# A change to a kernel

A Trainium2 kernel in raw Bass. Each change is traced through the code before it is run; then its result is given, and at the end why.

## The inputs

From the reference program:

~~~python
kernel_name = 'mk_gnn_resnorm_d2_gnn_r32_424d79'
~~~

The reference program's inputs, by name, type and shape:

~~~text
x: float32 [3125, 128]
src: int32 [100000]
dst: int32 [100000]
edge_type_9: int32 [100000]
L0_gnn_W_msg: float32 [128, 128]
L0_gnn_b_msg: float32 [128]
L0_gnn_edge_embed: float32 [9, 128]
L0_gnn_W_ih: float32 [384, 128]
L0_gnn_W_hh: float32 [384, 128]
L0_gnn_b_ih: float32 [384]
L0_gnn_b_hh: float32 [384]
L1_gnn_w_self1: float32 [128, 256]
L1_gnn_w_neigh1: float32 [128, 256]
L1_gnn_b1: float32 [256]
L1_gnn_w_self2: float32 [256, 128]
L1_gnn_w_neigh2: float32 [256, 128]
L1_gnn_b2: float32 [128]
~~~

## The kernel

This version passes the check below. Parts that the changes do not touch are left out, as marked.

~~~python
import concourse.bass as bass
from concourse import mybir
from contextlib import ExitStack
N, E, F, H2, NTYPE = 3125, 100000, 128, 256, 9
P = 128
TILES = -(-N // P)
LAST = N - (TILES - 1) * P
LASTW = 64
DW = (TILES - 1) * P + LASTW
CHUNKS = -(-E // P)
FULL = E // P
TAIL = E - FULL * P
U = 6
V = U // 2
SHARES = ((0, 1, 2), (3, 4, 5), (6, 7))
LEAST = len(SHARES)
assert CHUNKS < 1 << 10 and -(-CHUNKS // U) < 1 << 8 and TILES * -(-CHUNKS // U) < 1 << 12
LAG = 3
DIVIDE = -(-(1 << 16) // U)
assert all(n * DIVIDE >> 16 == n // U for n in range(CHUNKS + U)) and (CHUNKS + U) * DIVIDE < 1 << 24
CP = CHUNKS + LEAST * U
DIGITS, GROUPS, BITS = 8, 3, 3
MAIN = GROUPS * P
assert DIGITS * BITS <= 24 and DIGITS * GROUPS == TILES - 1
SPAN = MAIN + (LAST + -LAST % 4)
TURNED = MAIN + P
PLANES = TURNED + (DIGITS - 1) * MAIN
PAD_DST = 4000
CENTER = N // 2
NC = TILES // 4
PARTS = 3
CUTS = {"early": (0, 14, 22, TILES), "p1": (0, 7, 12, TILES), "p2": (0, 9, 18, TILES)}
SCRATCH = 2048
def graph_kernel(nc, x, xT, dst_c, dst_t, src_c, src_t, typ_c, typ_t, wmsgT, bmsg, embed, wihT, whhT,
                 bgate, wself1, wneigh1, b1, wself2, wneigh2, b2, x1_dram, y_dram, res_dram, out):
    fp32, bf16, fp16 = mybir.dt.float32, mybir.dt.bfloat16, mybir.dt.float16
    i32, u32 = mybir.dt.int32, mybir.dt.uint32
    ALU, ACT, AX = mybir.AluOpType, mybir.ActivationFunctionType, mybir.AxisListType
    SIZE = {fp32: 4, i32: 4, u32: 4, bf16: 2, fp16: 2}
    ds = bass.ds
    ctx = ExitStack()
    top = [nc.sbuf_base + (-nc.sbuf_base) % 32]
    def nbytes(shape, dt):
        n = SIZE[dt]
        for s in shape[1:]:
            n *= s
        return n + (-n) % 32
    def place(region, name, shape, dt):
        t = nc.alloc_sbuf_tensor_at(name, shape, dt, offset=region[0])
        region[0] += nbytes(shape, dt)
        return t
    def region(size):
        at = top[0]
        top[0] += size + (-size) % 32
        return at
    def sb(name, shape, dt):
        return place(top, name, shape, dt)
    part_bytes = TILES * PARTS * F * 2
    AT_at = region(TILES * DW * 2)
    AT = place([AT_at], "AT", [P, TILES, DW], bf16)
    A_at, B_at, W_at = region(part_bytes), region(part_bytes), region(CP * NTYPE * 2 + TURNED * 4 + 64)
    r = [A_at]
    digits = place(r, "digits", [P, PLANES], i32)
    packedT = place(r, "packedT", [P, TURNED], i32)
    D = place(r, "D", [P, U, P], bf16)
    D_one = place(r, "D_one", [P, U, P], bf16)
    bmsg_b, emb_s = (place(r, n, [NTYPE, F], fp32) for n in ("bmsg_b", "emb_s"))
    assert r[0] <= A_at + part_bytes
    r = [A_at]
    raw_dst, raw_src, raw_typ = (place(r, n, [P, CP], i32) for n in ("raw_dst", "raw_src", "raw_typ"))
    first_i = place(r, "first_i", [TILES, CHUNKS], i32)
    last_i = place(r, "last_i", [TILES, CHUNKS], i32)
    r = [AT_at]
    src_high = place(r, "src_high", [P, CP], i32)
    src_low = place(r, "src_low", [P, CP], i32)
    src_digit = place(r, "src_digit", [P, CP], i32)
    src_w = place(r, "src_w", [P, CP], fp32)
    src_wi = place(r, "src_wi", [P, CP], fp32)
    passed = place(r, "passed", [TILES, CHUNKS], bf16)
    r = [B_at]
    dst2 = place(r, "dst2", [P, CP, 2], fp16)
    w2 = place(r, "w2", [P, CP, 2], bf16)
    col4 = place(r, "col4", [P, CP, 4], fp16)
    S = place(r, "S", [P, U, SPAN], bf16)
    assert r[0] <= B_at + part_bytes
    r = [W_at]
    T = place(r, "T", [P, CP, NTYPE], bf16)
    packed = place(r, "packed", [P, TURNED], fp32)
    x1p = place([A_at], "x1p", [P, TILES, PARTS, F], bf16)
    xp = place([B_at], "xp", [P, TILES, PARTS, F], bf16)
    xstage = place([W_at], "xstage", [P, TILES, F], fp32)
    slot = [place([W_at + 2048 * k], f"slot{k}", [P, 512], fp32) for k in range(8)]
    assert W_at + 8 * 2048 <= top[0]
    iota_h = sb("iota_h", [P, SPAN], fp16)
    tile_off = sb("tile_off", [P, TILES + 1], fp32)
    iota_t = sb("iota_t", [P, 2, P], fp16)
    zero = sb("zero", [P, P], bf16)
    Cn = sb("Cn", [P, 4 * (NC + 1), NTYPE], fp32)
    c_stage = sb("c_stage", [P, 4, NTYPE], fp32)
    count = sb("count", [P, TILES, DIGITS], fp32)
    ident = sb("ident", [P, P], fp32)
    ones = sb("ones", [P, P], fp32)
    before = sb("before", [TILES, TILES], fp32)
    thr = sb("thr", [TILES, 2], fp32)
    tcol = sb("tcol", [TILES, 8], fp32)
    tcol_i = sb("tcol_i", [TILES, 2], i32)
    table = sb("table", [1, 3 * 32], i32)
    shifted = sb("shifted", [1, 2 * 32], i32)
    entries = sb("entries", [1, 32], i32)
    verdict = sb("verdict", [P, 1], fp32)
    flag = sb("flag", [1, 4], fp32)
    flag_i = sb("flag_i", [1, 4], i32)
    ideg = sb("ideg", [P, TILES], fp32)
    wmsg_s = sb("wmsg_s", [F, F], fp32)
    wih_s = sb("wih_s", [F, 3, F], fp32)
    whh_s = sb("whh_s", [F, 3, F], fp32)
    ws1 = sb("ws1", [F, 2, F], fp32)
    wn1 = sb("wn1", [F, 2, F], fp32)
    ws2 = sb("ws2", [F, 2, F], fp32)
# ... lines 120 to 133 left out
    g_onehot = place(r, "g_onehot", [P, TILES * P], fp32)
    g_src = place(r, "g_src", [P, CP], i32)
    g_dst_i = place(r, "g_dst_i", [P, CP], i32)
    g_typ_i = place(r, "g_typ_i", [P, CP], i32)
    g_dst = place(r, "g_dst", [P, CP], fp32)
    g_typ = place(r, "g_typ", [P, CP], fp32)
    g_idx = place(r, "g_idx", [P, 1], i32)
    g_rows = place(r, "g_rows", [P, F], fp32)
# ... lines 142 to 144 left out
    with ctx:
        PS = ctx.enter_context(nc.psum_tensor("PS", [P, 8, 512], fp32))
        sems = {}
        def sem(name):
            if name not in sems:
                sems[name] = ctx.enter_context(nc.semaphore(name))
            return sems[name]
# ... lines 152 to 159 left out
        def tile_entry(eng, t):
            entry = eng.value_load(entries[0:1, ds(t, 1)], min_val=0, max_val=(1 << 30) - 1)
            lo = (entry & 1023).with_bounds(min_val=0, max_val=CHUNKS - 1)
            nb = ((entry >> 10) & 255).with_bounds(min_val=LEAST, max_val=-(-CHUNKS // U))
            st = (entry >> 18).with_bounds(min_val=0, max_val=TILES * -(-CHUNKS // U))
            return lo, nb, st
        def settle(eng, name):
            eng.sem_inc(sem(name), 1)
        def by_twos(q, start, end):
            return q.with_bounds(min_val=start, max_val=end - 2 + (end - start) % 2)
        def first_chunk(lo, i):
            return (lo + i * U).with_bounds(min_val=0, max_val=CP - U)
        def is_general(eng):
            return eng.value_load(flag_i[0:1, 0:1], min_val=0, max_val=1)
        def general_rows(dve, v, general):
            def call(n):
                with dve.If(general):
                    if n == 0:
                        dve.wait_ge(sem("g_edges_in"), 96)
                        v.tensor_copy(g_dst[:, :], g_dst_i[:, :])
                        v.tensor_scalar(g_typ[:, :], g_typ_i[:, :], 0.0, float(NTYPE - 1), ALU.max, ALU.min).then_inc(sem("g_start"), 1)
                    else:
                        dve.wait_ge(sem("g_copied"), n)
                        v.memset(flag[:, 2:3], 0.0).then_inc(sem("g_start"), 1)
                    dve.wait_ge(sem("g_start"), n + 1)
                    with dve.Fori(0, CHUNKS) as c:
                        dve.wait_ge(sem("g_used"), c + n * CHUNKS)
                        v.tensor_scalar(g_onehot[:, :], g_iota[:, :], g_dst[:, ds(c, 1)], None, ALU.is_equal).then_inc(sem("g_onehot_set"), 1)
                        if n == 0:
                            v.tensor_scalar(g_rows[:, 0:NTYPE], g_iota[:, 0:NTYPE], g_typ[:, ds(c, 1)], None, ALU.is_equal).then_inc(sem("g_types_set"), 1)
                        else:
                            v.tensor_copy(g_idx[:, :], g_src[:, ds(c, 1)]).then_inc(sem("g_idx_set"), 1)
                with dve.Else():
                    dve.nop()
            return call
        def plane(f):
            return (TURNED + (f - 1) * MAIN, MAIN) if f else (0, TURNED)
        block = ctx.enter_context(nc.Block())
        def is_general_after_flag(eng):
            eng.wait_ge(sem("flag_set"), 1)
            return is_general(eng)
        @block.sync
        def _(sp):
            sp.wait_ge(sem("pads_set"), 1)
            for name, ti, m, t in (("dst_in", raw_dst, dst_c, dst_t), ("src_in", raw_src, src_c, src_t),
                                   ("typ_in", raw_typ, typ_c, typ_t)):
                sp.dma_start(ti[:, 0:FULL], m).then_inc(sem(name), 16)
# ... lines 207 to 225 left out
            def pass1(q, w, cols, rows):
                if not isinstance(q, int) or q > 0:
                    sp.wait_ge(sem("p1_y"), q)
                sp.dma_start(slot[2][:, 0:cols], xT[:, ds(q * 512, cols)]).then_inc(sem("p1_xT_in"), 16)
                sp.wait_ge(sem("p1_x1"), q + 1)
                if rows == P:
                    sp.dma_start(x1_dram[ds(q * 512, 512), :].rearrange("(t p) f -> p t f", p=P),
                                 slot[5][:, :].rearrange("p (t f) -> p t f", f=F)).then_inc(sem("p1_x1_out"), 16)
                else:
                    sp.dma_start(x1_dram[ds(q * 512, LASTW), :], slot[5][0:LASTW, 0:F]).then_inc(sem("p1_x1_out"), 16)
            sp.wait_ge(sem("x_split"), NC + 1)
            with sp.Fori(0, NC) as q:
# ... lines 238 to 240 left out
            def rows_dma(dram, sl, q, last, store, name):
                if last:
                    at, tile_rows = dram[ds(q * 512, LASTW), :], sl[0:LASTW, 0:F]
                else:
                    at = dram[ds(q * 512, 512), :].rearrange("(t p) f -> p t f", p=P)
                    tile_rows = sl[:, :].rearrange("p (t f) -> p t f", f=F)
                to, of = (at, tile_rows) if store else (tile_rows, at)
                sp.dma_start(to, of).then_inc(sem(name), 16)
            def pass2_store(q, last):
                sp.wait_ge(sem("p2_yf"), q + 1)
                rows_dma(y_dram, slot[4], q, last, True, "p2_y_out")
                sp.wait_ge(sem("p2_res"), q + 1)
                rows_dma(res_dram, slot[5], q, last, True, "p2_res_out")
# ... lines 254 to 265 left out
            def rows_in(q, par, last=False):
                if not isinstance(q, int) or q >= 2:
                    sp.wait_ge(sem("p3_sum"), 3 * (q - 1))
                rows_dma(res_dram, slot[par], q, last, False, f"p3_in{par}")
                rows_dma(x1_dram, slot[2 + par], q, last, False, f"p3_in{par}")
            def rows_out(q, par):
                sp.wait_ge(sem("p3_out"), q + 1)
                rows_dma(out, slot[6 + par], q, False, True, f"p3_stored{par}")
            sp.wait_ge(sem("p2_done"), 1)
            rows_in(0, 0)
            rows_in(1, 1)
            with sp.Fori(0, NC - 2, 2) as q:
                q = by_twos(q, 0, NC - 2)
                rows_in(q + 2, 0)
                rows_out(q, 0)
                rows_in(q + 3, 1)
                rows_out(q + 1, 1)
            rows_in(NC, 0, last=True)
            rows_out(NC - 2, 0)
            rows_out(NC - 1, 1)
            sp.wait_ge(sem("p3_out"), NC + 1)
            sp.dma_start(out[NC * 512:N, :], slot[6][0:LAST, 0:F]).then_inc(sem("p3_stored0"), 16)
            sp.wait_ge(sem("p3_stored0"), 16 * (NC // 2 + 1))
            sp.wait_ge(sem("p3_stored1"), 16 * (NC // 2))
        @block.gpsimd
        def _(pool):
            g = nc.gpsimd
            g.memset(raw_dst[:, FULL:CP], PAD_DST)
            g.memset(raw_src[:, FULL:CP], 0)
            g.memset(raw_typ[:, FULL:CP], 0).then_inc(sem("pads_set"), 1)
            g.iota(iota_h[:, :], pattern=[[1, SPAN]], base=0, channel_multiplier=0, allow_small_or_imprecise_dtypes=True)
            g.iota(tile_off[:, :], pattern=[[P, TILES + 1]], base=-CENTER, channel_multiplier=0, allow_small_or_imprecise_dtypes=True)
            g.iota(thr[:, :], pattern=[[P, 2]], base=0, channel_multiplier=P, allow_small_or_imprecise_dtypes=True)
            g.memset(zero[:, :], 0.0)
            g.memset(ones[:, :], 1.0)
            g.memset(eps[:, :], 1e-5)
            g.memset(Cn[:, TILES:, :], 0.0)
            g.memset(before[:, :], 1.0)
            g.memset(ident[:, :], 0.0).then_inc(sem("filled"), 1)
            pool.wait_ge(sem("filled"), 1)
            g.affine_select(out=before[:, :], in_=before[:, :], compare_op=ALU.is_gt, fill=0.0,
                            base=0, pattern=[[1, TILES]], channel_multiplier=-1)
            g.affine_select(out=ident[:, :], in_=ident[:, :], compare_op=ALU.not_equal, fill=1.0,
                            base=0, pattern=[[-1, P]], channel_multiplier=1).then_inc(sem("consts"), 1)
            def tile_iota(t, par):
                g.tensor_tensor(iota_t[:, par, :], iota_h[:, 0:P], tile_off[:, ds(t, 1)].to_broadcast([P, P]), ALU.add).then_inc(sem("iota_t_set"), 1)
            g.memset(packed[:, SPAN:], 0.0)
            tile_iota(0, 0)
            tile_iota(1, 1)
            pool.wait_ge(sem("entries_set"), 1)
            with pool.Fori(1, TILES, 2) as t:
                t = by_twos(t, 1, TILES)
                for n in range(2):
                    if n == 0:
                        _, _, st = tile_entry(pool, t)
                        pool.wait_ge(sem("D_one_set"), st * 2)
                        tile_iota(t + 1, 0)
                    else:
                        _, _, st = tile_entry(pool, t + 1)
                        pool.wait_ge(sem("D_one_set"), st * 2)
                        tile_iota(t + 2, 1)
            pool.wait_ge(sem("tiles_summed"), TILES)
            g.memset(xp[:, TILES - 1, :, :], 0.0).then_inc(sem("xp_zeroed"), 1)
            pool.wait_ge(sem("digits_stored"), (TILES + 1) * DIGITS)
            g.memset(x1p[:, TILES - 1, :, :], 0.0).then_inc(sem("x1p_zeroed"), 1)
            general = is_general_after_flag(pool)
            with pool.If(general):
                pool.wait_ge(sem("early_sums"), 1)
                g.memset(g_dst_i[:, FULL:CP], PAD_DST)
                g.memset(g_src[:, FULL:CP], 0)
                g.memset(g_typ_i[:, FULL:CP], 0)
                g.memset(g_sum[:, TILES:, :], 0.0)
                g.iota(g_iota[:, :], pattern=[[1, TILES * P]], base=0, channel_multiplier=0,
                       allow_small_or_imprecise_dtypes=True).then_inc(sem("g_pads_set"), 1)
            with pool.Else():
                pool.nop()
            def gather(call, table_dram):
                with pool.If(general):
                    with pool.Fori(0, CHUNKS) as c:
                        pool.wait_ge(sem("g_idx_set"), c + (call - 1) * CHUNKS + 1)
                        settle(pool, "pool_settled")
                        g.indirect_dma_start(g_rows[:, :], None, table_dram,
                                             bass.IndirectOffsetOnAxis(ap=g_idx[:, 0:1].bitcast(u32), axis=0)).then_inc(sem("g_rows_in"), 16)
                with pool.Else():
                    pool.nop()
            def low_parts(name, target, q, last):
                rows, k = (LASTW, 1) if last else (P, 4)
                full = slot[5 if name == "p1" else 4][0:rows, 0:k * F].rearrange("p (t f) -> p t f", f=F)
                rest = slot[6 if name == "p1" else 7][0:rows, 0:k * F].rearrange("p (t f) -> p t f", f=F)
                hi, mid, low = (target[0:rows, ds(4 * q, k), n, :] for n in range(PARTS))
                pool.wait_ge(sem(f"{name}_hi"), q + 1)
                g.tensor_tensor(rest, full, hi, ALU.subtract).then_inc(sem(f"{name}_rest"), 1)
                pool.wait_ge(sem(f"{name}_mid"), q + 1)
                g.tensor_tensor(low, rest, mid, ALU.subtract).then_inc(sem(f"{name}_low"), 1)
# ... lines 360 to 377 left out
        def _(dve):
            v = nc.vector
            chain = [0]
            def then(ins):
                chain[0] += 1
                ins.then_inc(sem("dve_chain"), 1)
                dve.wait_ge(sem("dve_chain"), chain[0])
            dve.wait_ge(sem("ends_in"), 48)
            dve.wait_ge(sem("consts"), 1)
            then(v.tensor_scalar(passed[:, :], first_i[:, :], thr[:, 1:2], None, ALU.is_lt, ALU.add, accum_out=tcol[:, 0:1]))
            then(v.tensor_scalar(passed[:, 0:FULL], last_i[:, 0:FULL], thr[:, 0:1], None, ALU.is_lt, ALU.add, accum_out=tcol[:, 1:2]))
            then(v.tensor_scalar(tcol[:, 2:3], tcol[:, 1:2], float(CHUNKS - 1), None, ALU.min))
            then(v.tensor_tensor(tcol[:, 3:4], tcol[:, 0:1], tcol[:, 2:3], ALU.subtract))
            then(v.tensor_scalar(tcol[:, 4:5], tcol[:, 3:4], float((LEAST - 1) * U + 1), float(U - 1), ALU.max, ALU.add))
            then(v.tensor_scalar(tcol[:, 6:7], tcol[:, 4:5], float(DIVIDE), None, ALU.mult))
            then(v.tensor_copy(tcol_i[:, 0:1], tcol[:, 6:7]))
            then(v.tensor_scalar(tcol_i[:, 1:2], tcol_i[:, 0:1], 16, None, ALU.logical_shift_right))
            v.tensor_copy(tcol[:, 5:6], tcol_i[:, 1:2]).then_inc(sem("tile_columns"), 1)
            dve.wait_ge(sem("table_rows"), 1)
            then(v.tensor_copy(table[:, :].rearrange("a (n t) -> a n t", n=3)[:, :, 0:TILES],
                               PS[0:1, 6, 0:96].rearrange("a (n t) -> a n t", n=3)[:, :, 0:TILES]))
            v.tensor_scalar(shifted[:, 0:TILES], table[:, 32:32 + TILES], 10, None, ALU.logical_shift_left)
            then(v.tensor_scalar(shifted[:, 32:32 + TILES], table[:, 64:64 + TILES], 18, None, ALU.logical_shift_left))
            then(v.tensor_tensor(shifted[:, 0:TILES], shifted[:, 0:TILES], shifted[:, 32:32 + TILES], ALU.bitwise_or))
            v.tensor_tensor(entries[:, 0:TILES], table[:, 0:TILES], shifted[:, 0:TILES], ALU.bitwise_or)
            dve.wait_ge(sem("dst_in"), 32)
            v.tensor_scalar(dst2[:, :, :], raw_dst[:, :].unsqueeze(2).to_broadcast([P, CP, 2]), float(-CENTER), None, ALU.add).then_inc(sem("entries_set"), 1)
            dve.wait_ge(sem("src_in"), 32)
            v.tensor_scalar(src_high[:, :], raw_src[:, :], 10, 7, ALU.logical_shift_right, ALU.logical_shift_left)
            v.tensor_scalar(src_low[:, :], raw_src[:, :], P - 1, None, ALU.bitwise_and)
            then(v.tensor_scalar(src_digit[:, :], raw_src[:, :], 7, DIGITS - 1, ALU.logical_shift_right, ALU.bitwise_and))
            v.tensor_tensor(col4[:, :, :], src_high[:, :].unsqueeze(2).to_broadcast([P, CP, 4]), src_low[:, :].unsqueeze(2).to_broadcast([P, CP, 4]), ALU.add)
            v.tensor_scalar(src_w[:, :].bitcast(i32), src_digit[:, :], float(BITS << 23), float(127 << 23), ALU.mult, ALU.add)
            then(v.tensor_scalar(src_wi[:, :].bitcast(i32), src_digit[:, :], float(-(BITS << 23)), float(127 << 23), ALU.mult, ALU.add))
            v.tensor_copy(w2[:, :, :], src_w[:, :].unsqueeze(2).to_broadcast([P, CP, 2]))
            dve.wait_ge(sem("weights_in"), 16 * len(weights))
            v.tensor_tensor(rz_b[:, :], gate_b[:, 0:2], gate_b[:, 3:5], ALU.add)
            v.tensor_tensor(emb_b[:, :], emb_s[:, :], bmsg_b[:, :], ALU.add)
            dve.wait_ge(sem("typ_in"), 32)
            for k in range(NTYPE):
                compare = ALU.is_le if k == 0 else ALU.is_ge if k == NTYPE - 1 else ALU.is_equal
                ins = v.scalar_tensor_tensor(out=T[:, :, k], in0=raw_typ[:, :], scalar=float(k), in1=src_wi[:, :], op0=compare, op1=ALU.mult)
            ins.then_inc(sem("edges_set"), 1)
            dve.wait_ge(sem("edges_set"), 1)
            def take_digits(t, some):
                dve.wait_ge(sem("packedT_in"), t + 1)
                for f in some:
                    dve.wait_ge(sem("digits_stored"), t * DIGITS + (f + 1))
                    at, n = plane(f)
                    v.tensor_scalar(digits[:, at:at + n], packedT[:, 0:n], BITS * f, (1 << BITS) - 1, ALU.logical_shift_right,
                                    ALU.bitwise_and).then_inc(sem("digits_taken"), 1)
            def one_hots(c0, k, par, between_halves=lambda: None):
                for h in range(2):
                    if h == 1:
                        between_halves()
                    half, chunks = slice(h * V, h * V + V), ds(c0 + h * V, V)
                    dve.wait_ge(sem("items_done"), k * U + V * (h + 1))
                    v.tensor_tensor(D_one[:, half, :].rearrange("p u (a b) -> p u a b", b=2),
                                    iota_t[:, par, :].rearrange("p (a b) -> p a b", b=2).unsqueeze(1).to_broadcast([P, V, P // 2, 2]),
                                    dst2[:, chunks, :].unsqueeze(2).to_broadcast([P, V, P // 2, 2]), ALU.is_equal).then_inc(sem("D_one_set"), 1)
                    v.tensor_tensor(S[:, half, :].rearrange("p u (a b) -> p u a b", b=4),
                                    iota_h[:, 0:SPAN].rearrange("p (a b) -> p a b", b=4).unsqueeze(1).to_broadcast([P, V, SPAN // 4, 4]),
                                    col4[:, chunks, :].unsqueeze(2).to_broadcast([P, V, SPAN // 4, 4]), ALU.is_equal).then_inc(sem("S_set"), 1)
                    dve.wait_ge(sem("D_one_set"), k * 2 + (h + 1))
                    v.tensor_tensor(D[:, half, :].rearrange("p u (a b) -> p u a b", b=2),
                                    D_one[:, half, :].rearrange("p u (a b) -> p u a b", b=2),
                                    w2[:, chunks, :].unsqueeze(2).to_broadcast([P, V, P // 2, 2]), ALU.mult).then_inc(sem("D_set"), 1)
            def edge_rows(t, par, between):
                lo, nb, st = tile_entry(dve, t)
                dve.wait_ge(sem("iota_t_set"), t + 1)
                for i in range(LEAST - 1):
                    one_hots(first_chunk(lo, i), st + i, par, lambda: between(i))
                between(LEAST - 1)
                with dve.Fori(LEAST - 1, nb) as i:
                    one_hots(first_chunk(lo, i), st + i, par)
            for t in range(LAG):
                edge_rows(t, t % 2, lambda i: None)
            with dve.Fori(LAG, TILES, 2) as t:
                t = by_twos(t, LAG, TILES)
                for n in range(2):
                    edge_rows(t + n, (LAG + n) % 2, lambda i: take_digits(t + n - LAG, SHARES[i]))
            def x_rest(c):
                dve.wait_ge(sem("x_hi"), c + 1)
                rows, k = (P, 4) if c < NC else (LAST, 1)
                staged = xstage[0:rows, 4 * c:4 * c + k, :]
                v.tensor_tensor(staged, staged, xp[0:rows, 4 * c:4 * c + k, 0, :], ALU.subtract).then_inc(sem("x_rest"), 1)
            x_rest(0)
            for c in range(NC + 1):
                rows, k = (P, 4) if c < NC else (LAST, 1)
                if c < NC:
# ... lines 468 to 478 left out
            dve.wait_ge(sem("digits_stored"), (TILES + 1) * DIGITS)
            v.tensor_reduce(verdict[:, :], count[:, :, :], AX.XY, ALU.add).then_inc(sem("verdict_set"), 1)
            dve.wait_ge(sem("verdict_sum"), 1)
            then(v.tensor_scalar(flag[:, 0:1], PS[0:1, 7, 0:1], float(E), None, ALU.not_equal))
            v.tensor_copy(flag_i[:, 0:1], flag[:, 0:1]).then_inc(sem("flag_set"), 1)
            general = is_general_after_flag(dve)
# ... lines 485 to 487 left out
            dve.wait_ge(sem("types_ready"), 1)
            then(v.tensor_reduce(ideg[:, :], Cn[:, 0:TILES, :], AX.X, ALU.add))
            then(v.tensor_scalar(ideg[:, :], ideg[:, :], 1.0, None, ALU.max))
            then(v.reciprocal(ideg[:, :], ideg[:, :]))
            def inverse_degrees(q, w):
                if not isinstance(q, int) or q > 0:
                    dve.wait_ge(sem("p2_deg_sum"), q)
                    dve.wait_ge(sem("p2_low"), q - 1)
                for n in range(-(-w // P)):
                    ins = v.tensor_copy(slot[7][:, n * P:(n + 1) * P], ideg[:, ds(4 * q + n, 1)].to_broadcast([P, P]))
                ins.then_inc(sem("p2_deg_rows"), 1)
            def pass1(q, w, last):
# ... lines 500 to 506 left out
                dve.wait_ge(sem("p1_low"), q)
                v.scalar_tensor_tensor(out=tt, in0=PS[:, 7, 0:w], scalar=gate_b[:, 5:6], in1=rr, op0=ALU.add, op1=ALU.mult).then_inc(sem("p1_t"), 1)
                dve.wait_ge(sem("p1_t"), 2 * q + 1)
                v.tensor_tensor(tt, tt, PS[:, 6, 0:w], ALU.add).then_inc(sem("p1_t"), 1)
                dve.wait_ge(sem("p1_n"), q + 1)
                v.tensor_tensor(rr, x_, nn, ALU.subtract).then_inc(sem("p1_e"), 1)
                v.tensor_tensor(tt, x_, nn, ALU.add).then_inc(sem("p1_e"), 1)
                dve.wait_ge(sem("p1_e"), 3 * q + 1)
                v.tensor_tensor(zz, zz, rr, ALU.mult).then_inc(sem("p1_e"), 1)
                dve.wait_ge(sem("p1_e"), 3 * q + 3)
                v.tensor_tensor(zz, zz, tt, ALU.add).then_inc(sem("p1_y"), 1)
                dve.wait_ge(sem("p1_yT"), q + 1)
                norm("p1", q, rows, k, lambda n: PS[0:rows, 3, n * F:(n + 1) * F], slot[5], "p1_x1")
            def norm(name, q, rows, k, row_of, to, done, par=None):
                for n in range(k):
                    ins = v.bn_stats(stats[0:rows, n, :], row_of(n))
# ... lines 523 to 532 left out
                for n in range(k):
                    ins = v.tensor_scalar(to[0:rows, n * F:(n + 1) * F], row_of(n), meanvar[0:rows, n, 0:1],
                                          rstd[0:rows, n:n + 1], ALU.subtract, ALU.mult)
                ins.then_inc(sem(done), 1)
            with dve.Fori(0, NC) as q:
# ... lines 538 to 546 left out
            def mean_neighbours(q, w):
                nT = slot[0][:, 0:w]
                dve.wait_ge(sem("p2_deg_sum"), q + 1)
                v.tensor_copy(nT, PS[:, 5, 0:w]).then_inc(sem("p2_deg"), 1)
                dve.wait_ge(sem("p2_deg"), q + 1)
                dve.wait_ge(sem("p2_agg"), q + 1)
                v.tensor_tensor(nT, nT, PS[:, 1 if isinstance(q, int) and q == 0 else 0, 0:w], ALU.mult).then_inc(sem("p2_n"), 1)
            def residual(q, last):
                rows, k = (LASTW, 1) if last else (P, 4)
                dve.wait_ge(sem("p2_y_sum"), q + 1)
                dve.wait_ge(sem("p2_res_out"), 16 * q)
                v.tensor_tensor(slot[5][0:rows, 0:k * F].rearrange("p (t f) -> p t f", f=F),
                                PS[0:rows, 4, 0:k * F].rearrange("p (t f) -> p t f", f=F),
                                b2_b[0:rows, :].unsqueeze(1).to_broadcast([rows, k, F]), ALU.add).then_inc(sem("p2_res"), 1)
            mean_neighbours(0, 512)
            with dve.Fori(1, NC) as q:
# ... lines 563 to 575 left out
            def pass3(q, par, last):
# ... lines 577 to 580 left out
                v.tensor_reduce(total.rearrange("p (t f) -> p t f", f=F),
                                PS[0:rows, 4 * par:4 * par + k, 0:PARTS * F].rearrange("p t (s f) -> p t f s", s=PARTS),
                                AX.X, ALU.add).then_inc(sem("p3_sum"), 1)
                dve.wait_ge(sem("p3_sum"), 3 * q + 1)
                dve.wait_ge(sem(f"p3_in{par}"), (q - par) * 16 + 32)
                for n in range(k):
                    cols = slice(n * F, (n + 1) * F)
                    ins = v.scalar_tensor_tensor(out=total[:, cols], in0=total[:, cols], scalar=ideg[0:rows, ds(4 * q + n, 1)],
                                                 in1=slot[par][0:rows, cols], op0=ALU.mult, op1=ALU.add)
                ins.then_inc(sem("p3_sum"), 1)
                dve.wait_ge(sem("p3_sum"), 3 * q + 2)
                v.tensor_tensor(total, total, slot[2 + par][0:rows, 0:k * F], ALU.add).then_inc(sem("p3_sum"), 1)
                dve.wait_ge(sem("p3_sum"), 3 * q + 3)
                dve.wait_ge(sem(f"p3_stored{par}"), (q - par) * 8)
# ... lines 595 to 600 left out
        @block.tensor
        def _(pe):
            mm = nc.tensor.matmul
            pe.wait_ge(sem("consts"), 1)
            pe.wait_ge(sem("tile_columns"), 1)
            mm(PS[0:1, 6, 0:TILES], tcol[:, 2:3], ident[0:TILES, 0:TILES], start=True, stop=True)
            mm(PS[0:1, 6, 32:32 + TILES], tcol[:, 5:6], ident[0:TILES, 0:TILES], start=True, stop=True)
            mm(PS[0:1, 6, 64:64 + TILES], tcol[:, 5:6], before[:, :], start=True, stop=True).then_inc(sem("table_rows"), 1)
            mm(PS[:, 7, 0:16], zero[:, :], zero[:, 0:16], start=True, stop=True).then_inc(sem("items_done"), U)
            zeros = zero[:, 0:1].to_broadcast([P, 512])
            zeros_b = zero[:, 0:1].to_broadcast([P, SPAN + NTYPE])
            def count_tile(t, par):
                lo, nb, st = tile_entry(pe, t)
                if not isinstance(t, int) or t >= 2:
                    pe.wait_ge(sem("packed_out"), t - 1)
                mm(PS[:, par, 0:SPAN + NTYPE], zero[:, :], zeros_b, start=True, stop=False)
                with pe.Fori(0, nb) as i:
                    k = st + i
                    c0 = first_chunk(lo, i)
                    for u in range(U):
                        if u % V == 0:
                            pe.wait_ge(sem("S_set"), k * 2 + (u // V + 1))
                            pe.wait_ge(sem("D_set"), k * 2 + (u // V + 1))
                        rows = D[:, u, :]
                        mm(PS[:, par, 0:SPAN], rows, S[:, u, :], start=False, stop=False)
                        mm(PS[:, par, SPAN:SPAN + NTYPE], rows, T[:, ds(c0 + u, 1), :], start=False, stop=False).then_inc(sem("items_done"), 1)
                mm(PS[:, par, 0:SPAN + NTYPE], zero[:, :], zeros_b, start=False, stop=True).then_inc(sem("tiles_summed"), 1)
            def turn_tile(t):
                pe.wait_ge(sem("packed_out"), t + 1)
                if not isinstance(t, int) or t > 0:
                    pe.wait_ge(sem("packedT_in"), t)
                for g in range(GROUPS + 1):
                    ins = nc.tensor.transpose(PS[:, 4, g * P:(g + 1) * P], packed[:, g * P:(g + 1) * P], ident[:, :])
                ins.then_inc(sem("turned"), 1)
            pe.wait_ge(sem("entries_set"), 1)
            count_tile(0, 0)
            with pe.Fori(1, TILES, 2) as t:
                t = by_twos(t, 1, TILES)
                count_tile(t, 1)
                turn_tile(t - 1)
                count_tile(t + 1, 0)
                turn_tile(t)
            def early_share(share):
                for j in range(CUTS["early"][share], CUTS["early"][share + 1]):
                    if j % 4 == 0:
                        pe.wait_ge(sem("x_split"), j // 4 + 1)
                    for s in range(PARTS):
                        ins = mm(PS[:, 0, :], xp[:, j, s, :], AT[:, j, 0:512],
                                 start=(j == 0 and s == 0), stop=(j == TILES - 1 and s == PARTS - 1))
                return ins
# ... lines 651 to 684 left out
            def agg_staged(name, q, w, bank=0):
                pe.wait_ge(sem(f"{name}_sum_staged"), q + 1)
                for n in range(-(-w // P)):
                    rows = min(P, w - n * P)
                    ins = nc.tensor.transpose(PS[:, bank, n * P:n * P + rows], g_stage[0:rows, n, :], ident[0:rows, 0:rows])
                ins.then_inc(sem(f"{name}_agg"), 1)
            def agg_share(name, parts, q, w, share):
# ... lines 692 to 696 left out
                with pe.Else():
                    for j in range(CUTS[name][share], CUTS[name][share + 1]):
                        for s in range(PARTS):
                            ins = mm(PS[:, 0, 0:w], parts[:, j, s, :], AT[:, j, ds(q * 512, w)],
                                     start=(j == 0 and s == 0), stop=(j == TILES - 1 and s == PARTS - 1))
                    if share == 2:
                        ins.then_inc(sem(f"{name}_agg"), 1)
                pe.nop()
            def turn_types(name, q, w):
                pe.wait_ge(sem(f"{name}_types_staged"), q + 1)
                for n in range(-(-w // P)):
                    rows = min(P, w - n * P)
                    ins = nc.tensor.transpose(PS[0:NTYPE, 2, n * P:n * P + rows], c_stage[0:rows, n, :], ident[0:rows, 0:rows])
                ins.then_inc(sem(f"{name}_typeT"), 1)
            def messages(q, w):
                pe.wait_ge(sem("p1_s"), q + 1)
                pe.wait_ge(sem("p1_c"), q + 1)
                pe.wait_ge(sem("p1_x1"), q)
                mm(PS[:, 3, 0:w], wmsg_s[:, :], slot[0][:, 0:w], start=True, stop=False)
                mm(PS[:, 3, 0:w], emb_b[:, :], slot[7][0:NTYPE, 0:w], start=False, stop=True).then_inc(sem("p1_m_sum"), 1)
            def gates(q, w):
                pe.wait_ge(sem("p1_m"), q + 1)
                pe.wait_ge(sem("p1_xT_in"), 16 * (q + 1))
                m, x_ = slot[1][:, 0:w], slot[2][:, 0:w]
                for g in range(2):
                    mm(PS[:, 4 + g, 0:w], wih_s[:, g, :], m, start=True, stop=False)
                    mm(PS[:, 4 + g, 0:w], whh_s[:, g, :], x_, start=False, stop=True)
                mm(PS[:, 7, 0:w], whh_s[:, 2, :], x_, start=True, stop=True)
                mm(PS[:, 6, 0:w], wih_s[:, 2, :], m, start=True, stop=True).then_inc(sem("p1_gates"), 1)
            def rows_back(q, w):
                pe.wait_ge(sem("p1_y"), q + 1)
                for n in range(-(-w // P)):
                    rows = min(P, w - n * P)
                    ins = nc.tensor.transpose(PS[0:rows, 3, n * P:(n + 1) * P], slot[4][:, n * P:n * P + rows], ident[:, :])
                ins.then_inc(sem("p1_yT"), 1)
            def agg(name, parts, q, w, between):
                if name == "p1":
                    pe.wait_ge(sem("p1_s"), q)
                elif not isinstance(q, int) or q > 1:
                    pe.wait_ge(sem("p2_n"), q)
                for share in range(3):
                    agg_share(name, parts, q, w, share)
                    between[share]()
# ... lines 740 to 747 left out
            def p1_step(q, w, wprev):
                agg("p1", xp, q, w, [lambda: messages(q - 1, wprev), lambda: gates(q - 1, wprev),
                                     lambda: rows_back(q - 1, wprev)])
                pe.wait_ge(sem("p1_c"), q)
                turn_types("p1", q, w)
            with pe.Fori(1, NC) as q:
                p1_step(q, 512, 512)
            def p2_first(j0, j1):
                pe.wait_ge(sem("p1_low"), -(-j1 // 4))
                with pe.If(general):
                    pe.nop()
                with pe.Else():
                    for j in range(j0, j1):
                        for s in range(PARTS):
                            mm(PS[:, 1, :], x1p[:, j, s, :], AT[:, j, 0:512], start=(j == 0 and s == 0), stop=False)
                pe.nop()
            def messages_first():
                p2_first(0, 5)
                messages(NC - 1, 512)
                p2_first(5, 6)
            def gates_first():
                gates(NC - 1, 512)
                p2_first(6, 13)
            agg("p1", xp, NC, LASTW, [messages_first, gates_first, lambda: None])
            pe.wait_ge(sem("p1_c"), NC)
            turn_types("p1", NC, LASTW)
# ... lines 774 to 793 left out
            def degrees(q, w):
                pe.wait_ge(sem("p2_deg_rows"), q + 1)
                if not isinstance(q, int) or q > 0:
                    pe.wait_ge(sem("p2_deg"), q)
                for n in range(-(-w // P)):
                    rows = min(P, w - n * P)
                    ins = nc.tensor.transpose(PS[:, 5, n * P:n * P + rows], slot[7][0:rows, n * P:(n + 1) * P], ident[0:rows, 0:rows])
                ins.then_inc(sem("p2_deg_sum"), 1)
            def hidden(q, w):
                pe.wait_ge(sem("p2_n"), q + 1)
                pe.wait_ge(sem("p2_x1c"), q + 1)
                pe.wait_ge(sem("p2_h"), 2 * q)
                for a in range(2):
                    mm(PS[:, 6 + a, 0:w], ws1[:, a, :], slot[3][:, 0:w], start=True, stop=False)
                    mm(PS[:, 6 + a, 0:w], wn1[:, a, :], slot[0][:, 0:w], start=False, stop=True).then_inc(sem("p2_h_sum"), 1)
# ... lines 809 to 830 left out
            def p2_step(q, w):
                def inputs():
                    hidden(q - 1, 512)
                    chunk_inputs(q, w)
                agg("p2", x1p, q, w, [inputs, lambda: degrees(q, w), lambda: second(q - 1, 512)])
# ... lines 836 to 859 left out
            def rows_staged(n, rows, q, par, done):
                mm(PS[0:rows, 4 * par + n, 0:F], ident[:, 0:rows], g_sum[:, ds(4 * q + n, 1), :].rearrange("p a f -> p (a f)"), start=True, stop=True)
                ins = mm(PS[0:rows, 4 * par + n, F:PARTS * F], zero[:, 0:rows], zero[:, 0:1].to_broadcast([P, (PARTS - 1) * F]), start=True, stop=True)
                if done:
                    ins.then_inc(sem("p3_agg"), 1)
            def agg_rows(q, par, last):
# ... lines 866 to 871 left out
                with pe.Else():
                    for n, rows in tiles:
                        for j in range(TILES):
                            ins = mm(PS[0:rows, 4 * par + n, 0:PARTS * F], AT[:, j, ds(q * 512 + n * P, rows)],
                                     xp[:, j, :, :].rearrange("p s f -> p (s f)"), start=(j == 0), stop=(j == TILES - 1))
                    ins.then_inc(sem("p3_agg"), 1)
# ... lines 878 to 895 left out
        def _(act):
            a = nc.scalar
            def packed_out(t, par):
                act.wait_ge(sem("tiles_summed"), t + 1)
                act.wait_ge(sem("turned"), t)
                a.activation(packed[:, 0:SPAN], PS[:, par, 0:SPAN], ACT.Copy)
                a.activation(Cn[:, ds(t, 1), :].rearrange("p a k -> p (a k)"), PS[:, par, SPAN:SPAN + NTYPE], ACT.Copy).then_inc(sem("packed_out"), 1)
            def packedT_in(t):
                act.wait_ge(sem("turned"), t + 1)
                act.wait_ge(sem("digits_taken"), t * DIGITS)
                a.activation(packedT[:, :], PS[:, 4, :], ACT.Copy).then_inc(sem("packedT_in"), 1)
            def store_digits(t, w, some=range(DIGITS)):
                for f in some:
                    act.wait_ge(sem("digits_taken"), t * DIGITS + f + 1)
                    at, n = plane(f)
                    a.activation(AT[:, f:f + n // P * DIGITS - DIGITS + 1:DIGITS, ds(t * P, w)],
                                 digits[:, at:at + n].rearrange("p (g m) -> p g m", m=P)[:, :, 0:w], ACT.Copy,
                                 accum_out=count[:, ds(t, 1), f:f + 1].rearrange("p a b -> p (a b)")).then_inc(sem("digits_stored"), 1)
            act.sem_inc(sem("digits_stored"), DIGITS)
            def tile_steps(t, par):
                if not isinstance(t, int) or t >= LAG:
                    for share in SHARES:
                        store_digits(t - LAG, P, share)
                if not isinstance(t, int) or t >= 1:
                    packed_out(t - 1, par)
                if not isinstance(t, int) or t >= 2:
                    packedT_in(t - 2)
            for t in range(LAG):
                tile_steps(t, (t - 1) % 2)
            with act.Fori(LAG, TILES, 2) as t:
                t = by_twos(t, LAG, TILES)
                for n in range(2):
                    tile_steps(t + n, n)
            packed_out(TILES - 1, (TILES - 1) % 2)
            for c in range(NC + 1):
                rows, k = (P, 4) if c < NC else (LAST, 1)
                act.wait_ge(sem(f"x_in{c}"), 16)
                if c == NC:
                    act.wait_ge(sem("xp_zeroed"), 1)
                a.activation(xp[0:rows, 4 * c:4 * c + k, 0, :], xstage[0:rows, 4 * c:4 * c + k, :], ACT.Copy).then_inc(sem("x_hi"), 1)
            store_digits(TILES - 3, P)
            packedT_in(TILES - 2)
            store_digits(TILES - 2, P)
            packedT_in(TILES - 1)
            store_digits(TILES - 1, LASTW)
            general = is_general_after_flag(act)
            def general_out(n):
                with act.If(general):
                    act.wait_ge(sem("g_summed"), n + 1)
                    if n == 0:
                        ins = a.activation(Cn[:, 0:TILES, :].rearrange("p t k -> p (t k)"), PS[:, 0, 0:TILES * NTYPE], ACT.Copy)
                    else:
                        for b in range(-(-TILES // 4)):
                            k = min(4, TILES - 4 * b)
                            ins = a.activation(g_sum[:, 4 * b:4 * b + k, :], PS[:, b, 0:k * F].rearrange("p (t f) -> p t f", f=F), ACT.Copy)
                    ins.then_inc(sem("g_copied"), 1)
                    act.wait_ge(sem("g_copied"), n + 1)
                with act.Else():
# ... lines 954 to 958 left out
            def sqrt_var(name, q, rows, k):
                act.wait_ge(sem(f"{name}_norm"), 3 * q + 2)
                a.activation(sd[0:rows, 0:k], meanvar[0:rows, 0:k, 1:2].rearrange("p t a -> p (t a)"), ACT.Sqrt, bias=eps[0:rows, :]).then_inc(sem(f"{name}_sd"), 1)
            def high_parts(name, target, full, rest, q, last):
                rows, k = (LASTW, 1) if last else (P, 4)
                if last:
                    act.wait_ge(sem("x1p_zeroed" if name == "p1" else "xp_zeroed"), 1)
                a.activation(target[0:rows, ds(4 * q, k), 0, :], full[0:rows, 0:k * F].rearrange("p (t f) -> p t f", f=F), ACT.Copy).then_inc(sem(f"{name}_hi"), 1)
                act.wait_ge(sem(f"{name}_rest"), q + 1)
                a.activation(target[0:rows, ds(4 * q, k), 1, :], rest[0:rows, 0:k * F].rearrange("p (t f) -> p t f", f=F), ACT.Copy).then_inc(sem(f"{name}_mid"), 1)
            def stage_types(name, q):
                a.activation(c_stage[:, :, :], Cn[:, ds(4 * q, 4), :], ACT.Copy).then_inc(sem(f"{name}_types_staged"), 1)
            def stage_sums(name, q):
                settle(act, "act_settled")
                with act.If(general):
                    a.activation(g_stage[:, :, :], g_sum[:, ds(4 * q, 4), :], ACT.Copy).then_inc(sem(f"{name}_sum_staged"), 1)
                with act.Else():
                    act.nop()
# ... lines 977 to 994 left out
            def normed(q, last):
                sqrt_var("p1", q, LASTW if last else P, 1 if last else 4)
                act.wait_ge(sem("p1_x1"), q + 1)
                high_parts("p1", x1p, slot[5], slot[6], q, last)
# ... lines 999 to 1013 left out
            def inputs_out(q, w):
                act.wait_ge(sem("p2_x1T"), q + 1)
                act.wait_ge(sem("p2_h_sum"), 2 * q)
                a.activation(slot[3][:, 0:w], PS[:, 2 if isinstance(q, int) and q == 0 else 1, 0:w], ACT.Copy).then_inc(sem("p2_x1c"), 1)
            def relu_rows(q, w):
                act.wait_ge(sem("p2_y_sum"), q)
                for n, sl in enumerate((slot[1], slot[6])):
                    act.wait_ge(sem("p2_h_sum"), 2 * q + n + 1)
                    a.activation(sl[:, 0:w], PS[:, 6 + n, 0:w], ACT.Relu, bias=b1_s[:, n:n + 1]).then_inc(sem("p2_h"), 1)
            def second_out(q, last):
                rows, k = (LASTW, 1) if last else (P, 4)
                act.wait_ge(sem("p2_y_sum"), q + 1)
                act.wait_ge(sem("p2_y_out"), 16 * q)
                act.wait_ge(sem("p2_low"), q)
                a.activation(slot[4][0:rows, 0:k * F], PS[0:rows, 3, 0:k * F], ACT.Copy).then_inc(sem("p2_yf"), 1)
                act.wait_ge(sem("p2_yf"), q + 1)
                high_parts("p2", xp, slot[4], slot[7], q, last)
# ... lines 1031 to 1048 left out
def kernel(**inputs):
# ... lines 1050 to 1066 left out
    args = [nc.dram_tensor(k, v.shape, mybir.dt.from_np(v.dtype), kind="ExternalInput").ap() for k, v in arrays.items()]
    fp32 = mybir.dt.float32
    scratch = [nc.dram_tensor(k, (DW, F), fp32, kind="Internal").ap() for k in ("x1_rows", "y_rows", "res_rows")]
    out = nc.dram_tensor("out_rows", (N, F), fp32, kind="ExternalOutput").ap()
# ... lines 1071 to 1073 left out
~~~

## The check

Each version is built for the chip and then run in the instruction-level simulator with its race detector on. The run must end, and the outputs must be finite and agree with the reference within bounds. A version can fail by a data race, a semaphore race, a deadlock, NaN or inf, wrong values, a read of memory that it has not written, or a refusal by the build. The simulator fills memory that was never written with NaN and refuses most reads of bytes that still belong to an earlier tile.

## Change 1, to the kernel above

~~~diff
--- before.py
+++ after.py
@@ -62,8 +62,8 @@
     r = [A_at]
     digits = place(r, "digits", [P, PLANES], i32)
     packedT = place(r, "packedT", [P, TURNED], i32)
-    D = place(r, "D", [P, U, P], bf16)
-    D_one = place(r, "D_one", [P, U, P], bf16)
+    D = place(r, "D", [P, 2, P, V], bf16)
+    D_one = place(r, "D_one", [P, 2, P, V], bf16)
     bmsg_b, emb_s = (place(r, n, [NTYPE, F], fp32) for n in ("bmsg_b", "emb_s"))
     assert r[0] <= A_at + part_bytes
     r = [A_at]
@@ -78,10 +78,12 @@
     src_wi = place(r, "src_wi", [P, CP], fp32)
     passed = place(r, "passed", [TILES, CHUNKS], bf16)
     r = [B_at]
-    dst2 = place(r, "dst2", [P, CP, 2], fp16)
-    w2 = place(r, "w2", [P, CP, 2], bf16)
-    col4 = place(r, "col4", [P, CP, 4], fp16)
-    S = place(r, "S", [P, U, SPAN], bf16)
+    dst_f = place(r, "dst_f", [P, CP], fp16)
+    w_b = place(r, "w_b", [P, CP], bf16)
+    col = place(r, "col", [P, CP], fp16)
+    S = place(r, "S", [P, 2, SPAN, V], bf16)
+    iota_v = place(r, "iota_v", [P, SPAN, V], fp16)
+    iota_t = place(r, "iota_t", [P, 2, P, V], fp16)
     assert r[0] <= B_at + part_bytes
     r = [W_at]
     T = place(r, "T", [P, CP, NTYPE], bf16)
@@ -91,9 +93,8 @@
     xstage = place([W_at], "xstage", [P, TILES, F], fp32)
     slot = [place([W_at + 2048 * k], f"slot{k}", [P, 512], fp32) for k in range(8)]
     assert W_at + 8 * 2048 <= top[0]
-    iota_h = sb("iota_h", [P, SPAN], fp16)
+    iota_h = sb("iota_h", [P, P], fp16)
     tile_off = sb("tile_off", [P, TILES + 1], fp32)
-    iota_t = sb("iota_t", [P, 2, P], fp16)
     zero = sb("zero", [P, P], bf16)
     Cn = sb("Cn", [P, 4 * (NC + 1), NTYPE], fp32)
     c_stage = sb("c_stage", [P, 4, NTYPE], fp32)
@@ -293,7 +294,8 @@
             g.memset(raw_dst[:, FULL:CP], PAD_DST)
             g.memset(raw_src[:, FULL:CP], 0)
             g.memset(raw_typ[:, FULL:CP], 0).then_inc(sem("pads_set"), 1)
-            g.iota(iota_h[:, :], pattern=[[1, SPAN]], base=0, channel_multiplier=0, allow_small_or_imprecise_dtypes=True)
+            g.iota(iota_v[:, :, :], pattern=[[1, SPAN], [0, V]], base=0, channel_multiplier=0, allow_small_or_imprecise_dtypes=True)
+            g.iota(iota_h[:, :], pattern=[[1, P]], base=0, channel_multiplier=0, allow_small_or_imprecise_dtypes=True)
             g.iota(tile_off[:, :], pattern=[[P, TILES + 1]], base=-CENTER, channel_multiplier=0, allow_small_or_imprecise_dtypes=True)
             g.iota(thr[:, :], pattern=[[P, 2]], base=0, channel_multiplier=P, allow_small_or_imprecise_dtypes=True)
             g.memset(zero[:, :], 0.0)
@@ -308,7 +310,7 @@
             g.affine_select(out=ident[:, :], in_=ident[:, :], compare_op=ALU.not_equal, fill=1.0,
                             base=0, pattern=[[-1, P]], channel_multiplier=1).then_inc(sem("consts"), 1)
             def tile_iota(t, par):
-                g.tensor_tensor(iota_t[:, par, :], iota_h[:, 0:P], tile_off[:, ds(t, 1)].to_broadcast([P, P]), ALU.add).then_inc(sem("iota_t_set"), 1)
+                g.tensor_tensor(iota_t[:, par, :, :], iota_v[:, 0:P, :], tile_off[:, ds(t, 1)].unsqueeze(2).to_broadcast([P, P, V]), ALU.add).then_inc(sem("iota_t_set"), 1)
             g.memset(packed[:, SPAN:], 0.0)
             tile_iota(0, 0)
             tile_iota(1, 1)
@@ -401,15 +403,15 @@
             then(v.tensor_tensor(shifted[:, 0:TILES], shifted[:, 0:TILES], shifted[:, 32:32 + TILES], ALU.bitwise_or))
             v.tensor_tensor(entries[:, 0:TILES], table[:, 0:TILES], shifted[:, 0:TILES], ALU.bitwise_or)
             dve.wait_ge(sem("dst_in"), 32)
-            v.tensor_scalar(dst2[:, :, :], raw_dst[:, :].unsqueeze(2).to_broadcast([P, CP, 2]), float(-CENTER), None, ALU.add).then_inc(sem("entries_set"), 1)
+            v.tensor_scalar(dst_f[:, :], raw_dst[:, :], float(-CENTER), None, ALU.add).then_inc(sem("entries_set"), 1)
             dve.wait_ge(sem("src_in"), 32)
             v.tensor_scalar(src_high[:, :], raw_src[:, :], 10, 7, ALU.logical_shift_right, ALU.logical_shift_left)
             v.tensor_scalar(src_low[:, :], raw_src[:, :], P - 1, None, ALU.bitwise_and)
             then(v.tensor_scalar(src_digit[:, :], raw_src[:, :], 7, DIGITS - 1, ALU.logical_shift_right, ALU.bitwise_and))
-            v.tensor_tensor(col4[:, :, :], src_high[:, :].unsqueeze(2).to_broadcast([P, CP, 4]), src_low[:, :].unsqueeze(2).to_broadcast([P, CP, 4]), ALU.add)
+            v.tensor_tensor(col[:, :], src_high[:, :], src_low[:, :], ALU.add)
             v.tensor_scalar(src_w[:, :].bitcast(i32), src_digit[:, :], float(BITS << 23), float(127 << 23), ALU.mult, ALU.add)
             then(v.tensor_scalar(src_wi[:, :].bitcast(i32), src_digit[:, :], float(-(BITS << 23)), float(127 << 23), ALU.mult, ALU.add))
-            v.tensor_copy(w2[:, :, :], src_w[:, :].unsqueeze(2).to_broadcast([P, CP, 2]))
+            v.tensor_copy(w_b[:, :], src_w[:, :])
             dve.wait_ge(sem("weights_in"), 16 * len(weights))
             v.tensor_tensor(rz_b[:, :], gate_b[:, 0:2], gate_b[:, 3:5], ALU.add)
             v.tensor_tensor(emb_b[:, :], emb_s[:, :], bmsg_b[:, :], ALU.add)
@@ -430,18 +432,15 @@
                 for h in range(2):
                     if h == 1:
                         between_halves()
-                    half, chunks = slice(h * V, h * V + V), ds(c0 + h * V, V)
+                    chunks = ds(c0 + h * V, V)
                     dve.wait_ge(sem("items_done"), k * U + V * (h + 1))
-                    v.tensor_tensor(D_one[:, half, :].rearrange("p u (a b) -> p u a b", b=2),
-                                    iota_t[:, par, :].rearrange("p (a b) -> p a b", b=2).unsqueeze(1).to_broadcast([P, V, P // 2, 2]),
-                                    dst2[:, chunks, :].unsqueeze(2).to_broadcast([P, V, P // 2, 2]), ALU.is_equal).then_inc(sem("D_one_set"), 1)
-                    v.tensor_tensor(S[:, half, :].rearrange("p u (a b) -> p u a b", b=4),
-                                    iota_h[:, 0:SPAN].rearrange("p (a b) -> p a b", b=4).unsqueeze(1).to_broadcast([P, V, SPAN // 4, 4]),
-                                    col4[:, chunks, :].unsqueeze(2).to_broadcast([P, V, SPAN // 4, 4]), ALU.is_equal).then_inc(sem("S_set"), 1)
+                    v.tensor_tensor(D_one[:, h, :, :], iota_t[:, par, :, :],
+                                    dst_f[:, chunks].unsqueeze(1).to_broadcast([P, P, V]), ALU.is_equal).then_inc(sem("D_one_set"), 1)
+                    v.tensor_tensor(S[:, h, :, :], iota_v[:, :, :],
+                                    col[:, chunks].unsqueeze(1).to_broadcast([P, SPAN, V]), ALU.is_equal).then_inc(sem("S_set"), 1)
                     dve.wait_ge(sem("D_one_set"), k * 2 + (h + 1))
-                    v.tensor_tensor(D[:, half, :].rearrange("p u (a b) -> p u a b", b=2),
-                                    D_one[:, half, :].rearrange("p u (a b) -> p u a b", b=2),
-                                    w2[:, chunks, :].unsqueeze(2).to_broadcast([P, V, P // 2, 2]), ALU.mult).then_inc(sem("D_set"), 1)
+                    v.tensor_tensor(D[:, h, :, :], D_one[:, h, :, :],
+                                    w_b[:, chunks].unsqueeze(1).to_broadcast([P, P, V]), ALU.mult).then_inc(sem("D_set"), 1)
             def edge_rows(t, par, between):
                 lo, nb, st = tile_entry(dve, t)
                 dve.wait_ge(sem("iota_t_set"), t + 1)
@@ -621,8 +620,8 @@
                         if u % V == 0:
                             pe.wait_ge(sem("S_set"), k * 2 + (u // V + 1))
                             pe.wait_ge(sem("D_set"), k * 2 + (u // V + 1))
-                        rows = D[:, u, :]
-                        mm(PS[:, par, 0:SPAN], rows, S[:, u, :], start=False, stop=False)
+                        rows = D[:, u // V, :, u % V]
+                        mm(PS[:, par, 0:SPAN], rows, S[:, u // V, :, u % V], start=False, stop=False)
                         mm(PS[:, par, SPAN:SPAN + NTYPE], rows, T[:, ds(c0 + u, 1), :], start=False, stop=False).then_inc(sem("items_done"), 1)
                 mm(PS[:, par, 0:SPAN + NTYPE], zero[:, :], zeros_b, start=False, stop=True).then_inc(sem("tiles_summed"), 1)
             def turn_tile(t):
~~~

### Trace

1. The diff, in order.
- Region A: `D` and `D_one` go from `[P, U, P]` to `[P, 2, P, V]`, with V = 3.
- Region B: `dst2`, `w2` and `col4` become `dst_f`, `w_b` and `col`, each `[P, CP]`. `S` becomes `[P, 2, SPAN, V]`. `iota_v` is new, and `iota_t` moves in as `[P, 2, P, V]`.
- Permanent space: `iota_h` shrinks to `[P, P]`, and `iota_t` leaves.
- Pool: a new `iota` fills `iota_v`; `tile_iota` reads `iota_v` and writes the wider `iota_t`.
- DVE: the three prepared columns lose their duplication, and `one_hots` uses the new layouts. The counts of `D_one_set`, `S_set` and `D_set` are unchanged.
- PE: operands become `D[:, u // V, :, u % V]` and `S[:, u // V, :, u % V]`.

2. Sizes. N = 3125 gives TILES = 25, LAST = 53, SPAN = 384 + 56 = 440, CHUNKS = 782, CP = 800. Each part region is 25·3·128·2 = 19200 bytes. Region B now holds three columns of 1600 (0 to 4800), `S` 5280 (to 10080), `iota_v` 2640 padded to 2656 (to 12736) and `iota_t` 1536 (to 14272). This is below 19200. `D` and `D_one` stay at 6·128·2 = 1536 bytes each, so region A is unchanged.

3. Do the indices name the same edges? Chunk c0 + 3h + j is column j of `dst_f[:, chunks]` with `chunks = ds(c0 + h * V, V)`. It lands in `D[:, h, :, j]`. PE takes u = 3h + j, so u = 0, 2, 3, 5 read (0,0), (0,2), (1,0), (1,2). `T[:, ds(c0 + u, 1), :]` has the same chunk. The products agree with the old ones.

4. Are the values exact? `dst_f` holds dst − 1562, and the pad gives 2438, which is even and representable in fp16. The largest `iota_t` value is 25·128 − 1562 + 127 = 1765. Columns reach at most 439. Comparisons stay exact, and `w_b` holds powers of two.

5. Are the operands legal? A dynamic start such as `dst_f[:, c0]` can be 2 bytes past a word. The Trainium skill's SBUF page asks only for element alignment, so this is legal. The matmul operands step 3 elements along the free dimension, with dim 0 still the partitions; the one-bank output is unchanged. `tile_off[:, ds(t, 1)].unsqueeze(2).to_broadcast([P, P, V])` is a free-dimension broadcast in SBUF, legal for GpSimd.

6. Who fills `iota_v` before its first read? Pool issues its `iota` before `g.memset(ident...)`, which raises `filled`, then waits `filled` and later runs `tile_iota(0, 0)`. Each core reads the partitions it wrote itself. DVE enters `one_hots` after `dve.wait_ge(sem("iota_t_set"), t + 1)`, behind those Pool instructions. Region B has no printed earlier user; `raw_*` lie in region A and `src_*` in the AT region. The start is closed.

7. Reuse of the two halves. DVE waits `items_done >= k * U + V * (h + 1)`. At k = 0 the initial U = 6 increments admit both halves (3 and 6). At k = 1 they need 9 and 12, so three matmul pairs of iteration 0 must be done for h = 0. That is exactly half 0. `D` waits on its own `D_one_set` count. This is the old protocol with the same byte split.

8. Who else owns region B later? `xp = place([B_at], "xp", [P, TILES, PARTS, F], bf16)`. A tile row takes 768 bytes. ACT writes part 0 of tiles 4c to 4c + 3 with the activation that raises `x_hi`, after `packed_out(TILES - 1, ...)`, thus after `tiles_summed >= 25`. Are all accesses to `iota_v` and `iota_t` before that?

9. DVE's accesses: PE closes tile 24 only after `S_set` and `D_set` for its last iteration. The `D` product follows `D_one_set`, so DVE's reads of `iota_v`, `iota_t`, `dst_f`, `w_b` and `col` are ordered before `tiles_summed` = 25. PE's reads of `S` are complete too.

10. Pool's accesses. The loop is `pool.Fori(1, TILES, 2)`: t = 1 makes tile_iota(2) and (3); t = 11 makes (12) and (13); the last trip, t = 23, makes (24) and then (25). The last call is real: `tile_off` has TILES + 1 columns. Its only wait is `D_one_set >= st * 2` with st of tile 24, that is, all tiles before 24 compared.

11. Who waits for tile_iota(25)? It raises `iota_t_set` to 26. DVE's greatest wait is t + 1 = 25 for t = 24. Thus DVE and PE can finish tile 24, raise `tiles_summed` to 25 and release ACT without any dependence on that instruction. Before the change it wrote its own permanent buffer, where no later owner existed.

12. Do the bytes meet? Call 25 writes `iota_t[:, 1]`, bytes 13504 to 14272 of region B. ACT at c = 4 writes tile 18 part 0, bytes 13824 to 14080. These overlap. The call also reads `iota_v[:, 0:P, :]`, bytes 10080 to 10848; ACT at c = 3 writes tile 13 part 0 at 9984 to 10240 and tile 14 part 0 from 10752. These overlap as well.

13. Could another line close it? `xp_zeroed` comes after the call on Pool, but in this loop ACT waits for it only `if c == NC`, c = 6. For c = 3 and 4 ACT waits on `x_in3` and `x_in4`, raised by DMA. The loads' issue waits are partly left out (207 to 225). They need order against the region W user `T`; no printed line ties them to `iota_t_set` 26. The loads apart, ACT's earlier waits are on PE and DVE, neither of which observed call 25.

14. Would timing hide it? Tile 24 runs at least LEAST = 3 iterations of DVE work, so the Pool call normally ends first and values would be right. That gives no semaphore order, and Pool runs independently of DVE and ACT.

15. Forecast: layouts, values, space and operands hold. The fault is the extra `tile_iota(25)`, whose read of `iota_v` and write of `iota_t` in region B are unordered with ACT's writes of `xp`. A race detector working from ordering should report a data race; the remaining doubt is a wait in the omitted DMA lines or a detector sensitive only to time overlap.

Verdict before the run: it fails with a data race (chance of passing: 27 in 100).

### Result

The version failed with a data race.

~~~text
RaceCondition: Single-core race (core 0)
WRITE(xp_76) without proper synchronization with prior op READ(iota_v_71) which is Pool instruction #47, but this WRITE is only synchronized with Pool instructions through #46.
Prior Instruction I-393 :  PL TensorTensor out=[dt.float16@iota_t_72_set+384:[[768, 128], [1, 384]]] in=[dt.float16@iota_v_71_set:[[1320, 128], [1, 384]], dt.float32@tile_off_87_set:R[Pool_tmp_398][[26, 128], [0, 128], [0, 3]]] op=AluOpType.add  update:S[iota_t_set]++1
Current Instruction I-5987 : ACT Activation wait:S[x_in3]>=16 out=[dt.bfloat16@xp_76_set+4608:[[9600, 128], [384, 4], [1, 128]]] in=[dt.float32@xstage_77_set+1536:[[3200, 128], [1, 512]], 0, 1, 0] func=ActivationFunctionType.Copy  update:S[x_hi]++1
~~~

## Trying a fix

Steps 10 to 13 found this. Pool #47 is `tile_iota(25)`, reading `iota_v_71`; ACT I-5987, waiting on `x_in3`, is the c = 3 write of `xp_76`. ACT must wait for all 26 increments of `iota_t_set` before its first `xp` write, which also covers step 12's `iota_t` overlap at c = 4.

~~~diff
--- before.py
+++ after.py
@@ -927,4 +927,5 @@
                     tile_steps(t + n, n)
             packed_out(TILES - 1, (TILES - 1) % 2)
+            act.wait_ge(sem("iota_t_set"), TILES + 1)
             for c in range(NC + 1):
                 rows, k = (P, 4) if c < NC else (LAST, 1)
~~~

Two initial calls and 12 trips of two give 26 increments, exactly TILES + 1, so the wait ends and follows every Pool access to `iota_v` and `iota_t`. Pool's last call needs only earlier tiles' `D_one_set`, so no waiting cycle arises. DVE's printed work on `xp` follows `x_hi`. No space or other count changes. Remaining risk lies in left-out lines and in later values or races that the first stop hid. Chance of passing: 90 in 100.

The patched version passed the check.

The run confirms that a wait for 26 on ACT orders its writes behind Pool's last call; the patched version was not run on a chip. The patch cures the fault. "ACT must wait for all 26 increments of `iota_t_set` before its first `xp` write" asks too much: c = 0 to 2 end below byte 9216, under `iota_v` at 10080, and c = 5 and 6 start at byte 15360, above `iota_t`'s end at 14272. Only the writes of c = 3 and 4 need the order, so the wait could stand just before c = 3.

## Why change 1 failed

Memory that gets a new owner needs an order behind every access of the old one, an unused prefetch included. Before the change `iota_h` and `iota_t` lay in permanent space with no later owner, so the call for tile 25 harmed nothing.

The Trainium skill's architecture page says engines run in parallel and unsynchronised access to the same memory is a real hazard. The named read feeds only the unused tile 25, but the same call's write of `iota_t` could overwrite tile 18 of `xp` on a chip. How likely that is was not measured.

The trace in hindsight. The forecast of a data race was right. Steps 10 to 13 decided it and hold. The access named by the message is the read of step 12, in its c = 3 pair.

Step 13 rested on left-out DMA lines. The result settles that doubt: the chain behind `x_in3` did not cover Pool's last call. It also settles step 15's doubt about the detector, which asks for order. Step 14's estimate that Pool normally ends first remains a guess. The c = 4 write pair, which the message does not name, is ordered in the patched version by the same wait.

To carry over. When a prefetched buffer moves into memory that another tensor reuses later, check the prefetch beyond the last consumer: the new owner's accesses to the same bytes must be ordered after that final, unused call, by a wait or by any chain that covers it, or the call must go. The consumers' waits here did not cover it.
